# A change to a kernel

A Trainium2 kernel in Tile for eight cores. Each change is traced through the code before it is run; then its result is given, and at the end why.

## The inputs

From the reference program:

~~~python
kernel_name = 'mk_seq_preln_d1_jaxref_r8_99ad74'
_drawn_inputs = setup_float32
def setup_float32(seed: int=0):
    np.random.seed(seed)
    _w = jnp.asarray
    def _L0_attn_setup():
        import jax, jax.numpy as jnp
        import numpy as np
        import math
        HIDDEN = 512
        NUM_HEADS = 32
        HEAD_DIM = HIDDEN // NUM_HEADS
        SCALE = 1.0 / HEAD_DIM
        def _alibi_slopes(n_heads: int) -> np.ndarray:
            cp2 = 2 ** math.floor(math.log2(n_heads))
            base = 2 ** (-2 ** (-(math.log2(cp2) - 3)))
            slopes = base ** np.arange(1, cp2 + 1, dtype=np.float32)
            if cp2 != n_heads:
                extra_base = 2 ** (-2 ** (-(math.log2(2 * cp2) - 3)))
                n_rem = min(cp2, n_heads - cp2)
                extra = extra_base ** np.arange(1, 1 + 2 * n_rem, 2, dtype=np.float32)
                slopes = np.concatenate([slopes, extra])
            return slopes.astype(np.float32)
        key = jax.random.key(0)
        k1, k2, k3, k4, k5 = jax.random.split(key, 5)
        B, S = (2, 256)
        return {'hidden_states': jax.random.normal(k1, (B, S, HIDDEN), dtype=jnp.float32), 'w_attn': jax.random.normal(k2, (HIDDEN, 3 * HIDDEN), dtype=jnp.float32) * 0.02, 'b_attn': jnp.zeros((3 * HIDDEN,), dtype=jnp.float32), 'w_proj': jax.random.normal(k3, (HIDDEN, HIDDEN), dtype=jnp.float32) * 0.02, 'b_proj': jnp.zeros((HIDDEN,), dtype=jnp.float32)}
    _L0_attn_in = _L0_attn_setup()
    def _L0_ffn_setup():
        import jax, jax.numpy as jnp
        import numpy as np
        HIDDEN = 512
        INTER = 1376
        key = jax.random.key(0)
        k0, k1, k2, k3 = jax.random.split(key, 4)
        scale_h = 1.0 / np.sqrt(HIDDEN)
        scale_i = 1.0 / np.sqrt(INTER)
        return {'x': jax.random.normal(k0, (4, 32, HIDDEN), dtype=jnp.float32), 'w_gate': jax.random.normal(k1, (INTER, HIDDEN), dtype=jnp.float32) * scale_h, 'w_up': jax.random.normal(k2, (INTER, HIDDEN), dtype=jnp.float32) * scale_h, 'w_down': jax.random.normal(k3, (HIDDEN, INTER), dtype=jnp.float32) * scale_i}
    _L0_ffn_in = _L0_ffn_setup()
    _d = {'L0_attn_hidden_states': _L0_attn_in['hidden_states'], 'L0_attn_w_attn': _L0_attn_in['w_attn'], 'L0_attn_b_attn': _L0_attn_in['b_attn'], 'L0_attn_w_proj': _L0_attn_in['w_proj'], 'L0_attn_b_proj': _L0_attn_in['b_proj'], 'L0_ffn_w_gate': _L0_ffn_in['w_gate'], 'L0_ffn_w_up': _L0_ffn_in['w_up'], 'L0_ffn_w_down': _L0_ffn_in['w_down']}
    _x0 = _d['L0_attn_hidden_states']
    _d['L0_attn_hidden_states'] = jax.random.normal(jax.random.fold_in(jax.random.key(0), 1), (4, 512, 512), dtype=_x0.dtype)
    del _x0
    return _d
def setup_float32(seed=0):
    import zlib
    import numpy as np
    out = dict(_drawn_inputs(seed))
    spreads = {'L0_attn_b_attn': (0.0, 0.1), 'L0_attn_b_proj': (0.0, 0.1)}
    factors = {}
    for name, (base, spread) in spreads.items():
        noise = np.random.default_rng([zlib.crc32(name.encode()), seed]).standard_normal(out[name].shape)
        drawn = base * np.exp(spread * noise) if base else spread * noise
        out[name] = jnp.asarray(drawn.astype(out[name].dtype))
    for name, factor in factors.items():
        out[name] = (out[name] * factor).astype(out[name].dtype)
    return out
def setup_inputs():
    return {k: jnp.asarray(v).astype(jnp.bfloat16) for k, v in setup_float32(0).items()}
~~~

## The kernel

This version passes the check below.

~~~python
import numpy as np
import ml_dtypes
import concourse.bass as bass
import concourse.tile as tile
from concourse import mybir
from concourse.kernels.custom_comms.operand import get_peer_info
from concourse.libnrt import PhysicalAddress, logical_to_physical_core_id
F32 = mybir.dt.float32
BF16 = mybir.dt.bfloat16
ACT = mybir.ActivationFunctionType
ALU = mybir.AluOpType
PSUM = bass.MemoryType.PSUM
ENG = mybir.EngineType
S, H, NH, HD, P = 512, 512, 32, 16, 128
NL = 16
NIT = 11
VC = 18
EPS = 1e-5
GROUP = [list(range(8))]
KTS = ((0, 1), (2, 3, 0, 1))
def input_shard_spec():
    batch = ("core_a", "core_b")
    return {
        "L0_attn_hidden_states": (batch, None, None),
        "L0_ffn_w_gate": (None, batch),
        "L0_ffn_w_up": (None, batch),
        "L0_ffn_w_down": (batch, None),
    }
def _decay_table():
    slopes = (2.0 ** (-0.25)) ** np.arange(1, NH + 1, dtype=np.float64)
    p = np.arange(P)
    tab = np.zeros((2, P, 4, NL), dtype=np.float64)
    for par in range(2):
        for d in range(4):
            tab[par, :, d, :] = np.exp(slopes[None, NL * par : NL * par + NL] * (p[:, None] - 64 - 128 * d))
    return tab.astype(np.float32)
def _head_masks():
    m = np.zeros((P, 2), dtype=np.float32)
    for p in range(P):
        m[p, (p // 16) % 2] = 1.0 / 16.0
    return m
def vidx(d, kt):
    return (0, 4, 7, 9)[d] + kt
def peer(arm, rank):
    dst = PhysicalAddress.from_phys(
        logical_to_physical_core_id(arm.logical - arm.logical % 8 + rank, 0), node_id=arm.pa.node_id
    )
    info = get_peer_info(arm.pa, dst)
    return {"pid": info.peer_pid, "routing_id": info.peer_routing_id, "dma_engine_mask": info.peer_dma_mask}
def lanes(arm, rank):
    return bin(peer(arm, rank)["dma_engine_mask"]).count("1")
def kernel(tc, ins, outs):
    nc = tc.nc
    out = outs[0]
    x = ins["L0_attn_hidden_states"]
    w_attn, b_attn = ins["L0_attn_w_attn"], ins["L0_attn_b_attn"]
    w_proj, b_proj = ins["L0_attn_w_proj"], ins["L0_attn_b_proj"]
    w_gate, w_up, w_down = ins["L0_ffn_w_gate"], ins["L0_ffn_w_up"], ins["L0_ffn_w_down"]
    ident_d = nc.inline_tensor(np.eye(P, dtype=np.float32).astype(ml_dtypes.bfloat16), name="identc")
    hm_d = nc.inline_tensor(_head_masks(), name="hmc")
    decay_d = nc.inline_tensor(_decay_table(), name="decayc")
    with (
        tc.tile_pool(name="const", bufs=1) as cp,
        tc.tile_pool(name="work", bufs=2) as wp,
        tc.tile_pool(name="prob", bufs=6) as pp,
        tc.tile_pool(name="psc", bufs=2, space=PSUM) as psc,
        tc.tile_pool(name="psa", bufs=2, space=PSUM) as psa,
        tc.tile_pool(name="psv", bufs=2, space=PSUM) as psv,
    ):
        xt = cp.tile([P, 4, H], BF16, name="xt")
        xv = x[0].rearrange("(t p) h -> t p h", p=P)
        for t in range(4):
            (nc.sync if t % 2 == 0 else nc.scalar).dma_start(out=xt[:, t, :], in_=xv[t])
        ident = cp.tile([P, P], BF16, name="ident")
        nc.scalar.dma_start(out=ident[:], in_=ident_d[:])
        par = nc.sync.snap(nc.sync.partition_id() % 2)
        wq = cp.tile([P, 4, 3, 2 * P], BF16, name="wq")
        wq_v = w_attn.rearrange("(k p) (j two c) -> two p k j c", p=P, j=3, two=2)
        wg_n = cp.tile([P, 6, P], BF16, name="wg_n")
        wu_n = cp.tile([P, 6, P], BF16, name="wu_n")
        wd_n = cp.tile([P, 768], BF16, name="wd_n")
        bqk_b = cp.tile([P, 2, 2], BF16, name="bqk_b")
        bqk_v = b_attn.rearrange("(j two c p) -> two p j c", j=3, two=2, p=P)
        bvr = cp.tile([P, 2 * P], BF16, name="bvr")
        nc.gpsimd.memset(bvr[:], 0.0)
        wtab = cp.tile([P, 4, NL], F32, name="wtab")
        for j in (1, 0):
            nc.sync.dma_start(out=wq[:, :, j, :], in_=wq_v[bass.ds(par, 1), :, :, j, :].squeeze(0))
        with nc.allow_non_contiguous_dma(reason="small bias"):
            for j in range(2):
                nc.sync.dma_start(out=bqk_b[:, j, :], in_=bqk_v[bass.ds(par, 1), :, j, :].squeeze(0))
        nc.sync.dma_start(out=wq[:, :, 2, :], in_=wq_v[bass.ds(par, 1), :, :, 2, :].squeeze(0))
        nc.sync.dma_start(out=bvr[0:1, :], in_=b_attn[bass.ds(2 * H + 256 * par, 256)].unsqueeze(0))
        nc.sync.dma_start(out=wtab[:], in_=decay_d[bass.ds(par, 1)].squeeze(0))
        nc.sync.dma_start(out=wg_n[:], in_=w_gate[bass.ds(par * 608, 768), :].rearrange("(m p) h -> p m h", p=P))
        nc.sync.dma_start(out=wu_n[:], in_=w_up[bass.ds(par * 608, 768), :].rearrange("(m p) h -> p m h", p=P))
        nc.sync.dma_start(out=wd_n[:], in_=w_down[:, bass.ds(par * 608, 768)])
        xres = cp.tile([P, 2, H], BF16, name="xres")
        nc.sync.dma_start(
            out=xres[:], in_=x[0].rearrange("(c two p) h -> two p c h", two=2, p=P)[bass.ds(par, 1)].squeeze(0)
        )
        wpj = cp.tile([P, 4, H], BF16, name="wpj")
        nc.sync.dma_start(out=wpj[:], in_=w_proj.rearrange("(k p) h -> p k h", p=P))
        hm = cp.tile([P, 2], F32, name="hm")
        nc.gpsimd.dma_start(out=hm[:], in_=hm_d[:])
        bpr = cp.tile([P, H], BF16, name="bpr")
        nc.gpsimd.memset(bpr[:], 0.0)
        nc.gpsimd.dma_start(out=bpr[0:1, :], in_=b_proj[:].unsqueeze(0))
        mhalf = cp.tile([P, 2], F32, name="mhalf")
        nc.vector.memset(mhalf[:], -0.5)
        warm = cp.tile([P, 512], BF16, name="warm")
        nc.vector.memset(warm[:], 0.0)
        scr = cp.tile([P, 2], F32, name="scr")
        nc.scalar.activation(out=scr[:], in_=mhalf[:], func=ACT.Exp)
        e0 = cp.tile([P, P], BF16, name="e0")
        nc.vector.memset(e0[:], 0.0)
        nc.vector.memset(e0[0:1, :], 1.0)
        vp = cp.tile([P, 10, NL, VC], BF16, name="vp")
        nc.gpsimd.memset(vp[:, :, :, 17:18], 1.0)
        wall = cp.tile([P, 8, 1536], BF16, name="wall")
        wdn = cp.tile([P, 8, 768], BF16, name="wdn")
        xatt = [cp.tile([P, 2, 2, P], BF16, name=f"xatt{c}") for c in range(2)]
        yall = [cp.tile([P, 8, H], BF16, name="yall0")] + [cp.tile([P, 8, H // 2], BF16, name=f"yall1{h}") for h in range(2)]
        att = [cp.tile([P, 2, 2, P], BF16, name=f"att{c}") for c in range(2)]
        wu = psa.tile([P, 512], F32, name="wu", tag="acc")
        for _ in range(11):
            nc.tensor.matmul(wu[:], lhsT=warm[:, 0:P], rhs=warm[:], start=True, stop=True)
        xnT = cp.tile([P, 4, S], BF16, name="xnT")
        xns = []
        for u in range(2):
            mv = wp.tile([P, 2, 2], F32, name="mv", tag="mva")
            for t in range(2):
                st = wp.tile([P, 6], F32, name="st", tag="sta")
                nc.vector.bn_stats(out=st[:], in_=xt[:, 2 * u + t, :])
                nc.vector.bn_aggr(out=mv[:, t, :], in_=st[:])
            rs = wp.tile([P, 2], F32, name="rs", tag="rsa")
            nc.vector.tensor_scalar_add(out=rs[:], in0=mv[:, :, 1], scalar1=EPS)
            nc.gpsimd.tensor_tensor(out=rs[:], in0=rs[:], in1=mhalf[:], op=ALU.pow)
            xns.append((mv, rs))
        def transpose_x(tt, pool, tag):
            mv, rs = xns[tt // 2]
            t = tt % 2
            xn = wp.tile([P, H], BF16, name="xn", tag="xn")
            nc.vector.tensor_scalar(
                out=xn[:], in0=xt[:, tt, :], scalar1=mv[:, t, 0:1], scalar2=rs[:, t : t + 1],
                op0=ALU.subtract, op1=ALU.mult,
            )
            pt = pool.tile([P, 4, P], BF16, name="pt", tag=tag)
            for k in range(4):
                nc.tensor.transpose(pt[:, k, :], xn[:, k * P : (k + 1) * P], ident[:])
            nc.scalar.copy(out=xnT[:, :, tt * P : (tt + 1) * P], in_=pt[:])
        bqk = cp.tile([P, 2, 2], F32, name="bqk")
        qm = cp.tile([P, 2, 4, 2, P], BF16, name="qm")
        kT = cp.tile([P, 2, S], BF16, name="kT")
        def qk_proj(u, i):
            pq = psa.tile([P, 2, 256], F32, name="pq", tag="acc")
            toks = slice(256 * u, 256 * u + 256)
            for j in (1, 0):
                for k in range(4):
                    nc.tensor.matmul(
                        pq[:, j, :], lhsT=wq[:, k, j, i * P : (i + 1) * P], rhs=xnT[:, k, toks], start=k == 0, stop=k == 3
                    )
            nc.scalar.activation(out=kT[:, i, toks], in_=pq[:, 1, :], func=ACT.Identity, bias=bqk[:, 1, i : i + 1])
            for hh in range(2):
                nc.vector.tensor_scalar(
                    out=qm[:, i, 2 * u : 2 * u + 2, hh, :],
                    in0=pq[:, 0, :].rearrange("p (t q) -> p t q", t=2),
                    scalar1=bqk[:, 0, i : i + 1],
                    scalar2=hm[:, hh : hh + 1],
                    op0=ALU.add,
                    op1=ALU.mult,
                )
        def v_proj(kt):
            pv = psa.tile([P, 2 * P], F32, name="pvp", tag="acc")
            for k in range(4):
                nc.tensor.matmul(
                    pv[:], lhsT=xnT[:, k, kt * P : (kt + 1) * P], rhs=wq[:, k, 2, :], start=k == 0, stop=False
                )
            nc.tensor.matmul(pv[:], lhsT=e0[:], rhs=bvr[:], start=False, stop=True)
            for d in range(4 - kt):
                nc.vector.tensor_tensor(
                    out=vp[:, vidx(d, kt), :, 0:16],
                    in0=pv[:].rearrange("p (h d) -> p h d", h=NL),
                    in1=wtab[:, d, :].unsqueeze(2).to_broadcast([P, NL, 16]),
                    op=ALU.mult,
                )
        mine = cp.tile([P, 1536], BF16, name="mine")
        mined = cp.tile([P, 768], BF16, name="mined")
        def weight_prep(j):
            src = (wg_n, wu_n, wd_n)[j]
            pt = psa.tile([P, 6, P], BF16, name="wt", tag="acc")
            for m in range(6):
                blk = src[:, m, :] if j < 2 else src[:, m * P : (m + 1) * P]
                nc.tensor.transpose(pt[:, m, :], blk, ident[:])
            dst = mine[:, j * 768 : (j + 1) * 768] if j < 2 else mined[:]
            nc.vector.tensor_copy(out=dst, in_=pt[:].rearrange("p m q -> p (m q)"))
        def weight_send(cc, dst, src, sem, local):
            inc = cc.remote_dma_broadcast_einops(
                dst[:], src[:], remote_sem=sem, repeat="R p f -> S p R f", local_sem=local
            )
            cc.wait_inc(sem, inc, acquire=[dst[:]])
        def scores(c, i, kt):
            t0 = max(kt, 2 * c)
            n = 2 * P * (2 * c + 2 - t0)
            pts = []
            sc = [psc.tile([P, 2, 512], F32, name="sc", tag="sc") for _ in range(2)]
            for g in range(4):
                rows = slice(32 * g, 32 * g + 32)
                nc.tensor.matmul(
                    sc[g // 2][:, g % 2, 0:n],
                    lhsT=kT[rows, i, kt * P : (kt + 1) * P],
                    rhs=qm[rows, i, t0 : 2 * c + 2, :, :],
                    start=True,
                    stop=True,
                )
            for u in range(2):
                pt = pp.tile([P, 2, 512], BF16, name="pt", tag="pt")
                nc.scalar.activation(out=pt[:, :, 0:n], in_=sc[u][:, :, 0:n], func=ACT.Exp)
                if kt >= 2 * c:
                    dg = pt[:, :, 0 : 2 * P].rearrange("p r (a q) -> p r a q", q=P)
                    nc.gpsimd.affine_select(
                        out=dg, in_=dg, pattern=[[0, 2], [0, 2], [1, P]], compare_op=ALU.is_ge, fill=0.0,
                        base=0, channel_multiplier=-1,
                    )
                pts.append(pt)
            return pts
        def attend(c, i, kt, pts, pv):
            t0 = max(kt, 2 * c)
            for g in range(4):
                for hh in range(2):
                    h = 2 * g + hh
                    for t in range(t0, 2 * c + 2):
                        o = (t - t0) * 2 * P + hh * P
                        nc.tensor.matmul(
                            pv[:, t - 2 * c, h, :],
                            lhsT=pts[g // 2][:, g % 2, o : o + P],
                            rhs=vp[:, vidx(t - kt, kt), 8 * i + h, :],
                            start=kt == KTS[c][0] and g == 0 and hh == 0 and t == t0,
                            stop=kt == KTS[c][-1] and g == 3 and hh == 1 and t == 2 * c + 1,
                        )
        def normalize(c, i, pv):
            rd = wp.tile([P, 2, 8], F32, name="rd", tag="rd")
            nc.vector.reciprocal(out=rd[:], in_=pv[:, :, :, 16])
            nc.vector.tensor_tensor(
                out=att[c][:, :, i, :].rearrange("p t (h d) -> p t h d", d=HD),
                in0=pv[:, :, :, 0:HD],
                in1=rd[:].unsqueeze(3).to_broadcast([P, 2, 8, HD]),
                op=ALU.mult,
            )
        def exchange(cc, c, parts, sem, local):
            n = 0
            for arm in tc.SwitchCoreId([ENG.Pool], n=128):
                r = arm.logical % 8
                pr = r % 2
                to = peer(arm, r ^ 1)
                n = 0
                for i in parts:
                    cc.remote_dma(xatt[c][:, pr, i, :], att[c][:, 1 - pr, i, :], remote_sem=sem, local_sem=local, **to)
                    n += lanes(arm, r ^ 1)
                for i in parts:
                    nc.gpsimd.tensor_copy(out=xatt[c][:, pr, i, :], in_=att[c][:, pr, i, :])
                cc.wait_inc(
                    local, n, acquire_for_writing=[att[c][:, 1 - pr, i, :] for i in parts], block_collective=True
                )
            cc.wait_inc(sem, n, acquire=[xatt[c][:, h, i, :] for h in range(2) for i in parts])
        def send_out(cc, piece, y, sem, local, rows, cols, queues):
            dst = yall[piece]
            for arm in tc.SwitchCoreId([ENG.Pool] + [q.engine for q in queues], n=128):
                r = arm.logical % 8
                to = peer(arm, 0)
                cc.remote_dma(dst[:, r, :], y[:], remote_sem=sem, local_sem=local, **to)
                cc.wait_inc(local, lanes(arm, 0), acquire_for_writing=[y[:]], block_collective=True)
                if r == 0:
                    tot = 0
                    for s in range(8):
                        pa = PhysicalAddress.from_phys(
                            logical_to_physical_core_id(arm.logical + s, 0), node_id=arm.pa.node_id
                        )
                        tot += bin(get_peer_info(pa, arm.pa).peer_dma_mask).count("1")
                    cc.wait_inc(sem, tot, acquire=[dst[:]])
                    for b in range(4):
                        queues[b % len(queues)].dma_start(
                            out=out[b, rows, cols].rearrange("(two p) h -> p two h", two=2),
                            in_=dst[:, 2 * b : 2 * b + 2, :],
                        )
        def post(cc, c, pool, tag, width):
            po = psa.tile([P, 512], F32, name="po", tag="acc")
            nc.tensor.matmul(po[:], lhsT=ident[:], rhs=xres[:, c, :], start=True, stop=False)
            nc.tensor.matmul(po[:], lhsT=e0[:], rhs=bpr[:], start=False, stop=False)
            pt = psa.tile([P, 4, P], BF16, name="ptp", tag="acc")
            attnT = wp.tile([P, 4, P], BF16, name="attnT", tag="attnT")
            for i in range(2):
                for h in range(2):
                    nc.tensor.transpose(pt[:, 2 * h + i, :], xatt[c][:, h, i, :], ident[:])
            nc.vector.tensor_copy(out=attnT[:], in_=pt[:])
            for k in range(4):
                nc.tensor.matmul(po[:], lhsT=attnT[:, k, :], rhs=wpj[:, k, :], start=False, stop=k == 3)
            yield
            st = wp.tile([P, 6], F32, name="st", tag="stb")
            mv = wp.tile([P, 2], F32, name="mv", tag="mvb")
            rs = wp.tile([P, 1], F32, name="rs", tag="rsb")
            xn = wp.tile([P, H], BF16, name="xn2", tag="xn2")
            nc.vector.bn_stats(out=st[:], in_=po[:])
            nc.vector.bn_aggr(out=mv[:], in_=st[:])
            nc.vector.tensor_scalar_add(out=rs[:], in0=mv[:, 1:2], scalar1=EPS)
            nc.gpsimd.tensor_tensor(out=rs[:], in0=rs[:], in1=mhalf[:, 0:1], op=ALU.pow)
            nc.vector.tensor_scalar(
                out=xn[:], in0=po[:], scalar1=mv[:, 0:1], scalar2=rs[:, 0:1], op0=ALU.subtract, op1=ALU.mult
            )
            x1 = wp.tile([P, H], F32, name="x1", tag="x1")
            nc.vector.tensor_copy(out=x1[:], in_=po[:])
            yield
            pt = psa.tile([P, 4, P], BF16, name="pt2", tag="acc")
            for k in range(4):
                nc.tensor.transpose(pt[:, k, :], xn[:, k * P : (k + 1) * P], ident[:])
            x2T = wp.tile([P, 4, P], BF16, name="x2T", tag="x2T")
            nc.vector.tensor_copy(out=x2T[:], in_=pt[:])
            yield
            hT = wp.tile([P, NIT, P], BF16, name="hT", tag="hT")
            for b0 in range(0, NIT, width):
                nb = min(width, NIT - b0)
                pg = pool.tile([P, 2, width, P], F32, name="pg", tag=tag)
                for j in range(2):
                    for b in range(nb):
                        it = b0 + b
                        half, m = (0, it) if it < 5 else (1, it - 5)
                        for k in range(4):
                            o = j * 768 + m * P
                            nc.tensor.matmul(
                                pg[:, j, b, :],
                                lhsT=wall[:, 2 * k + half, o : o + P],
                                rhs=x2T[:, k, :],
                                start=k == 0,
                                stop=k == 3,
                            )
                    if j == 0:
                        yield
                th = wp.tile([P, 4, P], F32, name="th", tag="th")
                nc.scalar.activation(out=th[:, 0:nb, :], in_=pg[:, 0, 0:nb, :], func=ACT.Tanh, scale=0.5)
                nc.vector.scalar_tensor_tensor(
                    out=th[:, 0:nb, :], in0=th[:, 0:nb, :], scalar=1.0, in1=pg[:, 0, 0:nb, :], op0=ALU.add, op1=ALU.mult
                )
                nc.vector.tensor_tensor(out=hT[:, b0 : b0 + nb, :], in0=th[:, 0:nb, :], in1=pg[:, 1, 0:nb, :], op=ALU.mult)
                yield
            ncol = 1 if c == 0 else 2
            w = H // ncol
            for hcol in range(ncol):
                js = 4 // ncol
                pd = psa.tile([P, js, P], F32, name="pd", tag="acc")
                for it in range(NIT):
                    half, m = (0, it) if it < 5 else (1, it - 5)
                    nc.tensor.matmul(
                        pd[:],
                        lhsT=hT[:, it, :],
                        rhs=wdn[:].rearrange("p (j two) f -> p j two f", two=2)[
                            :, js * hcol : js * hcol + js, half, m * P : m * P + P
                        ],
                        start=it == 0,
                        stop=it == NIT - 1,
                    )
                    if it % 4 == 3 and c == 0:
                        yield
                y = wp.tile([P, w], BF16, name="y", tag=f"y{c}")
                nc.vector.scalar_tensor_tensor(
                    out=y[:], in0=pd[:].rearrange("p j q -> p (j q)"), scalar=0.5, in1=x1[:, hcol * w : hcol * w + w],
                    op0=ALU.mult, op1=ALU.add,
                )
                piece = c + hcol
                send_out(
                    cc, piece, y, cc.sems[5 + piece], cc.sems[13 + piece], slice(2 * c * P, (2 * c + 2) * P),
                    slice(hcol * w, hcol * w + w), [nc.sync, nc.scalar] if piece == 2 else [nc.sync],
                )
        def early(cc):
            transpose_x(2, psa, "acc")
            transpose_x(3, psa, "acc")
            yield
            qk_proj(1, 0)
            yield
            qk_proj(1, 1)
            yield
            v_proj(2)
            v_proj(3)
            yield
            for j in range(3):
                weight_prep(j)
                if j == 1:
                    weight_send(cc, wall, mine, cc.sems[0], cc.sems[8])
                yield
            weight_send(cc, wdn, mined, cc.sems[1], cc.sems[9])
            yield
        def pump(gen, n):
            for _ in range(n):
                if next(gen, "end") == "end":
                    return
        with tc.collective(
            replica_groups=GROUP,
            shared_outs=[wall[:], wdn[:], xatt[0][:], xatt[1][:]] + [t[:] for t in yall],
            sems=16,
        ) as cc:
            nc.gpsimd.tensor_copy(out=bqk[:], in_=bqk_b[:])
            transpose_x(0, psv, "pv")
            transpose_x(1, psv, "pv")
            qk_proj(0, 0)
            qk_proj(0, 1)
            for d in range(4):
                n = 4 - d
                v0 = vidx(d, 0)
                nc.gpsimd.tensor_copy(
                    out=vp[:, v0 : v0 + n, :, 16:17],
                    in_=wtab[:, d, :].unsqueeze(1).unsqueeze(3).to_broadcast([P, n, NL, 1]),
                )
            units = [(c, i, kt) for c in range(2) for i in range(2) for kt in KTS[c]]
            pend = scores(*units[0])
            v_proj(0)
            v_proj(1)
            filler = early(cc)
            pvs = {}
            for n, (c, i, kt) in enumerate(units):
                cur = pend
                if n == 3:
                    pump(filler, 1000)
                if n + 1 < len(units):
                    pend = scores(*units[n + 1])
                if (c, i) not in pvs:
                    pvs[c, i] = psv.tile([P, 2, 8, VC], F32, name="pv", tag="pv")
                attend(c, i, kt, cur, pvs[c, i])
                if n < 3:
                    pump(filler, 2)
                if kt == KTS[c][-1]:
                    normalize(c, i, pvs[c, i])
                    if c == 1:
                        if i == 0:
                            for s, (dst, src) in enumerate(((wall, mine), (wdn, mined))):
                                cc.wait_inc(
                                    cc.sems[8 + s], nc.gpsimd.remote_dma_broadcast_local_sem_inc,
                                    acquire_for_writing=[src[:]], block_collective=True,
                                )
                            nc.gpsimd.memset(
                                wdn[0:32].rearrange("p (j two) f -> p j two f", two=2)[:, :, 1, 0:128], 0.0
                            )
                        exchange(cc, 1, [i], cc.sems[3 + i], cc.sems[11 + i])
                    elif i == 1:
                        exchange(cc, 0, [0, 1], cc.sems[2], cc.sems[10])
                        filler = post(cc, 0, psa, "acc", 2)
                if n in (5, 6, 7):
                    pump(filler, 1)
                elif n >= 8:
                    pump(filler, 2)
            pump(filler, 1000)
            pump(post(cc, 1, psc, "sc", 4), 1000)
~~~

## The check

Each version is built for the chip and then run in the instruction-level simulator with its race detector on. The run must end, and the outputs must be finite and agree with the reference within bounds. A version can fail by a data race, a semaphore race, a deadlock, NaN or inf, wrong values, a read of memory that it has not written, or a refusal by the build. The simulator fills memory that was never written with NaN and refuses most reads of bytes that still belong to an earlier tile. Tile gives a tile its slot at its first write; tiles of one tag take their slots in the order in which the code first writes them, while other ready work may be reordered; a deadlock over slots is found when the kernel is built. The race detector takes semaphore waits and drains, with what follows from them, as order. Queue order serves between TensorE's matmuls and transposes, except in the row-tile case below; on another engine it does not order a compute instruction's write after an earlier compute instruction's read, whatever the distance. It also counts as data races, when nothing orders them, two engines on one PSUM bank and 32-partition quadrant, reads included; two matmuls from different row tiles of one tiling mode into one bank and quadrant; and two Pool instructions in which different Q7 cores both read or both write the same 16 partitions, the cores being counted from each operand's start partition. A wait on an engine's compute instruction covers its earlier compute instructions. Most reads of SBUF or PSUM bytes last written under another tensor's name are refused, padding included.

## Change 1, to the kernel above

~~~diff
--- before.py
+++ after.py
@@ -263,13 +263,16 @@
                     local, n, acquire_for_writing=[att[c][:, 1 - pr, i, :] for i in parts], block_collective=True
                 )
             cc.wait_inc(sem, n, acquire=[xatt[c][:, h, i, :] for h in range(2) for i in parts])
-        def send_out(cc, piece, y, sem, local, rows, cols, queues):
+        def send_out(cc, piece, y, sem, rows, cols, queues):
             dst = yall[piece]
-            for arm in tc.SwitchCoreId([ENG.Pool] + [q.engine for q in queues], n=128):
+            src_v = dst[:].rearrange("p (b two) h -> two p b h", two=2)
+            dst_v = out[:, rows, cols].rearrange("b (two p) h -> two p b h", two=2)
+            def store():
+                for two in range(2):
+                    queues[two].dma_start(out=dst_v[two], in_=src_v[two])
+            for arm in tc.SwitchCoreId([ENG.Pool] + ([ENG.SP] if piece == 0 else []), n=128):
                 r = arm.logical % 8
-                to = peer(arm, 0)
-                cc.remote_dma(dst[:, r, :], y[:], remote_sem=sem, local_sem=local, **to)
-                cc.wait_inc(local, lanes(arm, 0), acquire_for_writing=[y[:]], block_collective=True)
+                cc.remote_dma(dst[:, r, :], y[:], remote_sem=sem, **peer(arm, 0))
                 if r == 0:
                     tot = 0
                     for s in range(8):
@@ -278,24 +281,30 @@
                         )
                         tot += bin(get_peer_info(pa, arm.pa).peer_dma_mask).count("1")
                     cc.wait_inc(sem, tot, acquire=[dst[:]])
-                    for b in range(4):
-                        queues[b % len(queues)].dma_start(
-                            out=out[b, rows, cols].rearrange("(two p) h -> p two h", two=2),
-                            in_=dst[:, 2 * b : 2 * b + 2, :],
-                        )
-        def post(cc, c, pool, tag, width):
-            po = psa.tile([P, 512], F32, name="po", tag="acc")
+                    if piece == 0:
+                        store()
+                elif piece > 0:
+                    nc.gpsimd.memset(dst[:].bitcast(F32), 0.0)
+            if piece > 0:
+                store()
+        def post(cc, c, pp_, pg_, width):
+            pool, tag = pp_
+            po = pool.tile([P, 512], F32, name="po", tag=tag)
             nc.tensor.matmul(po[:], lhsT=ident[:], rhs=xres[:, c, :], start=True, stop=False)
             nc.tensor.matmul(po[:], lhsT=e0[:], rhs=bpr[:], start=False, stop=False)
-            pt = psa.tile([P, 4, P], BF16, name="ptp", tag="acc")
+            yield
+            pt = pool.tile([P, 4, P], BF16, name="ptp", tag=tag)
             attnT = wp.tile([P, 4, P], BF16, name="attnT", tag="attnT")
             for i in range(2):
                 for h in range(2):
-                    nc.tensor.transpose(pt[:, 2 * h + i, :], xatt[c][:, h, i, :], ident[:])
-            nc.vector.tensor_copy(out=attnT[:], in_=pt[:])
-            for k in range(4):
-                nc.tensor.matmul(po[:], lhsT=attnT[:, k, :], rhs=wpj[:, k, :], start=False, stop=k == 3)
-            yield
+                    nc.tensor.transpose(pt[:, 2 * i + h, :], xatt[c][:, h, i, :], ident[:])
+                eng = nc.vector.tensor_copy if i == 0 else nc.vector.tensor_copy
+                eng(out=attnT[:, 2 * i : 2 * i + 2, :], in_=pt[:, 2 * i : 2 * i + 2, :])
+            for i in range(2):
+                for h in range(2):
+                    nc.tensor.matmul(
+                        po[:], lhsT=attnT[:, 2 * i + h, :], rhs=wpj[:, 2 * h + i, :], start=False, stop=i + h == 2
+                    )
             st = wp.tile([P, 6], F32, name="st", tag="stb")
             mv = wp.tile([P, 2], F32, name="mv", tag="mvb")
             rs = wp.tile([P, 1], F32, name="rs", tag="rsb")
@@ -304,18 +313,23 @@
             nc.vector.bn_aggr(out=mv[:], in_=st[:])
             nc.vector.tensor_scalar_add(out=rs[:], in0=mv[:, 1:2], scalar1=EPS)
             nc.gpsimd.tensor_tensor(out=rs[:], in0=rs[:], in1=mhalf[:, 0:1], op=ALU.pow)
-            nc.vector.tensor_scalar(
-                out=xn[:], in0=po[:], scalar1=mv[:, 0:1], scalar2=rs[:, 0:1], op0=ALU.subtract, op1=ALU.mult
-            )
             x1 = wp.tile([P, H], F32, name="x1", tag="x1")
-            nc.vector.tensor_copy(out=x1[:], in_=po[:])
-            yield
-            pt = psa.tile([P, 4, P], BF16, name="pt2", tag="acc")
-            for k in range(4):
-                nc.tensor.transpose(pt[:, k, :], xn[:, k * P : (k + 1) * P], ident[:])
+            nc.scalar.copy(out=x1[:], in_=po[:])
+            yield
+            pt = pool.tile([P, 4, P], BF16, name="pt2", tag=tag)
             x2T = wp.tile([P, 4, P], BF16, name="x2T", tag="x2T")
-            nc.vector.tensor_copy(out=x2T[:], in_=pt[:])
-            yield
+            for hf in range(2):
+                eng = nc.vector if hf == 0 else nc.gpsimd
+                cols = slice(256 * hf, 256 * hf + 256)
+                eng.tensor_scalar(
+                    out=xn[:, cols], in0=x1[:, cols], scalar1=mv[:, 0:1], scalar2=rs[:, 0:1],
+                    op0=ALU.subtract, op1=ALU.mult,
+                )
+                for k in (2 * hf, 2 * hf + 1):
+                    nc.tensor.transpose(pt[:, k, :], xn[:, k * P : (k + 1) * P], ident[:])
+                nc.vector.tensor_copy(out=x2T[:, 2 * hf : 2 * hf + 2, :], in_=pt[:, 2 * hf : 2 * hf + 2, :])
+            yield
+            pool, tag = pg_
             hT = wp.tile([P, NIT, P], BF16, name="hT", tag="hT")
             for b0 in range(0, NIT, width):
                 nb = min(width, NIT - b0)
@@ -367,8 +381,8 @@
                 )
                 piece = c + hcol
                 send_out(
-                    cc, piece, y, cc.sems[5 + piece], cc.sems[13 + piece], slice(2 * c * P, (2 * c + 2) * P),
-                    slice(hcol * w, hcol * w + w), [nc.sync, nc.scalar] if piece == 2 else [nc.sync],
+                    cc, piece, y, cc.sems[5 + piece], slice(2 * c * P, (2 * c + 2) * P),
+                    slice(hcol * w, hcol * w + w), [nc.sync, nc.scalar if piece == 2 else nc.sync],
                 )
         def early(cc):
             transpose_x(2, psa, "acc")
@@ -381,12 +395,7 @@
             v_proj(2)
             v_proj(3)
             yield
-            for j in range(3):
-                weight_prep(j)
-                if j == 1:
-                    weight_send(cc, wall, mine, cc.sems[0], cc.sems[8])
-                yield
-            weight_send(cc, wdn, mined, cc.sems[1], cc.sems[9])
+            weight_prep(2)
             yield
         def pump(gen, n):
             for _ in range(n):
@@ -395,13 +404,18 @@
         with tc.collective(
             replica_groups=GROUP,
             shared_outs=[wall[:], wdn[:], xatt[0][:], xatt[1][:]] + [t[:] for t in yall],
-            sems=16,
+            sems=13,
         ) as cc:
             nc.gpsimd.tensor_copy(out=bqk[:], in_=bqk_b[:])
             transpose_x(0, psv, "pv")
             transpose_x(1, psv, "pv")
+            units = [(c, i, kt) for c in range(2) for i in range(2) for kt in KTS[c]]
             qk_proj(0, 0)
+            pend = scores(*units[0])
             qk_proj(0, 1)
+            weight_prep(0)
+            weight_prep(1)
+            weight_send(cc, wall, mine, cc.sems[0], cc.sems[8])
             for d in range(4):
                 n = 4 - d
                 v0 = vidx(d, 0)
@@ -409,8 +423,6 @@
                     out=vp[:, v0 : v0 + n, :, 16:17],
                     in_=wtab[:, d, :].unsqueeze(1).unsqueeze(3).to_broadcast([P, n, NL, 1]),
                 )
-            units = [(c, i, kt) for c in range(2) for i in range(2) for kt in KTS[c]]
-            pend = scores(*units[0])
             v_proj(0)
             v_proj(1)
             filler = early(cc)
@@ -435,16 +447,22 @@
                                     cc.sems[8 + s], nc.gpsimd.remote_dma_broadcast_local_sem_inc,
                                     acquire_for_writing=[src[:]], block_collective=True,
                                 )
+                        exchange(cc, 1, [i], cc.sems[3 + i], cc.sems[11 + i])
+                        if i == 0:
                             nc.gpsimd.memset(
                                 wdn[0:32].rearrange("p (j two) f -> p j two f", two=2)[:, :, 1, 0:128], 0.0
                             )
-                        exchange(cc, 1, [i], cc.sems[3 + i], cc.sems[11 + i])
                     elif i == 1:
                         exchange(cc, 0, [0, 1], cc.sems[2], cc.sems[10])
-                        filler = post(cc, 0, psa, "acc", 2)
+                        weight_send(cc, wdn, mined, cc.sems[1], cc.sems[9])
+                        filler = post(cc, 0, (psa, "acc"), (psa, "acc"), 2)
                 if n in (5, 6, 7):
                     pump(filler, 1)
                 elif n >= 8:
-                    pump(filler, 2)
+                    pump(filler, 1)
+            last = post(cc, 1, (psv, "pv"), (psc, "sc"), 4)
+            pump(last, 1)
+            pump(filler, 4)
+            pump(last, 1)
             pump(filler, 1000)
-            pump(post(cc, 1, psc, "sc", 4), 1000)
+            pump(last, 1000)
~~~

### Trace

1. Hunks in order.
- `send_out`: loses `local`, its wait and the per-batch stores. It gains views `src_v`/`dst_v` and `store()`. Pieces 1 and 2 store on every core, with a Pool memset of `yall[1..2]` on cores other than 0.
- `post`: takes two (pool, tag) pairs, has a new yield after the residual matmuls, reorders `attnT`, makes `x1` on ScalarE, and normalizes half on VectorE and half on Pool.
- Call sites: `sems=13`, and the `send_out` call has fewer arguments.
- `early`: keeps only `weight_prep(2)`.
- Prologue: `scores(*units[0])` is moved up, as are `weight_prep(0)`, `weight_prep(1)` and the `wall` send.
- Loop: the `wdn` memset follows `exchange(1,[0])`, the `wdn` send follows `exchange(0)`, and pump counts change.

2. Semaphores. Indices used are 0, 1 (weight remote), 2, 3, 4 (exchange remote), 5, 6, 7 (`5 + piece`), 8, 9 (weight local), and 10, 11, 12 (exchange local). The highest is 12, so 13 suffice. No two purposes share an index, so each wait can be met only by its own increments.

3. Does dropping `acquire_for_writing=[y[:]]` let `y` be overwritten while its DMA reads it? Tag `y0` has one tile, and `y1` has two (hcol 0, 1) over `bufs=2`. No slot of either tag is written twice. Arrival is still counted: core 0 executes `cc.wait_inc(sem, tot, acquire=[dst[:]])`, with `tot` summed over 8 senders. Whether the collective's exit demands a local semaphore is not printed.

4. Store geometry. `dst` is [128, 8, w]. `src_v[two]` is [128, 4, w], with slot 2b+two at index b. `dst_v[two]` is rows `rows.start + 128*two + p` of batch b. The old form put slot 2b+two at the same rows. For piece 1, w = 256 and both sides are [128, 4, 256]. Partitions stay in dim 0 of the SBUF side, as the Trainium skill requires for DMA. `queues` now always has two entries.

5. Who writes `dst` before the common store? On core 0, eight remote DMAs followed by the Pool wait do. On cores 1 to 7 nobody sends there, since all sends go to `peer(arm, 0)`, but `elif piece > 0` runs `nc.gpsimd.memset(dst[:].bitcast(F32), 0.0)`, covering all 8*256 bf16 as 8*128 fp32 words. Every arm therefore ends with `dst` written or acquired on Pool, and the store after the switch is a tracked read of it. Does the memset race a remote write? None targets those cores. Could Tile hold the memset behind the un-awaited send, which names the same tile? `exchange` has the same shape: `xatt[c][:, pr, i, :]` is named by `remote_dma`, then written locally before any wait. The zeros go to cores 1 to 7's own `out`, which the old kernel left unwritten; the result is taken from core 0.

6. Engine lists. Piece 0 stores inside the arm on `nc.sync` twice, and SP is listed. Pieces 1 and 2 have only Pool work inside the arms, so `[ENG.Pool]` covers them. The ScalarE queue of piece 2 is used outside the switch.

7. `post` matmul indices. `attnT` slot 2i+h holds `xatt[c][:, h, i, :]` transposed, i.e. columns 256h+128i, which is `wpj` block 2h+i. The code pairs exactly those. The sequence (0,0), (0,1), (1,0), (1,1) sets `stop` when i+h==2, only at the last. The group opened by the `ident` matmul stays open over a yield; does another start clear its bits? `po` owns its bank, and the transposes go to `ptp` in another bank.

8. Shared bank inside `ptp` and `pt2`. VectorE copies slots 0-1 while TensorE may write slots 2-3 of the same bank, which would be a conflict if unordered. Tile serializes same-bank pairs of different engines within one tensor, so the second transposes wait. The same holds for `bn_stats` (VectorE) against `nc.scalar.copy` (ScalarE), both reading `po`.

9. The Pool half: `eng.tensor_scalar` reads `x1`, `mv` and `rs`, all SBUF, and writes `xn`. The Trainium skill bars Pool from PSUM; no operand is there. `x1` is written by ScalarE before both halves. All operands start at partition 0, so each Q7 core handles its own 16 partitions.

10. PSUM slots. `psv`/`pv` first writes: two transposes, `pv00`, `pv01`, `pv10`, `pv11`, then `po`, `ptp`, `pt2` of c=1. `po` takes the slot freed by `normalize(1,0)`, and `ptp` the one freed by `normalize(1,1)`. `pt2` follows the `attnT` copies, which free `ptp` without needing `pt2`. For c=0 in `psa`, `po` and `ptp` fill two slots, and `pt2` waits on `attnT` only. During `pump(last,1)`, `pump(filler,4)`, `pump(last,1)`, the last post touches only `psv`. Its `pg` in `psc` and `pd` in `psa` come after `pump(filler, 1000)`. No cycle forms.

11. SBUF tags of interleaved posts: `attnT`, `stb`, `mvb`, `rsb`, `xn2`, `x1`, `x2T` and `hT` have one tile per post, two in all, over `bufs=2`. `th` of c=1 starts after c=0 has finished.

12. Prologue. Unit (0,0,0) reads `kT` i=0 block 0 and `qm` i=0 tiles 0-1, all written by `qk_proj(0, 0)`. `weight_prep(0)` and `weight_prep(1)` fill both halves of `mine` (1536 columns) before `weight_send`. Could the Pool wait for `wall` deadlock across cores? Each core's send precedes its wait, and its inputs need `wg_n`, `wu_n`, `ident`, PE, VectorE and `acc` slots freed by VectorE and ScalarE. The Pool work these need (`rs`, `bqk` and the load of `hm`) comes earlier.

13. `early` now has six stages. n=0 takes transposes and `qk_proj(1,0)`, n=1 takes `qk_proj(1,1)` and V, n=2 takes `weight_prep(2)`; n=3 drains it. So `mined` is full before the `wdn` send after `exchange(0)` at n=3. The local wait on `sems[9]` comes at n=7, after that send.

14. The `wdn` memset must precede the `pd` reads and follow arrival. Arrival is acquired at n=3 and the memset is at n=7. Filler pumps at n=5..11 make 7 of the 15 yields before `pd` (3 + 6*2), so every reader is traced after the memset. The overlap zeroed, 32 rows of odd blocks, is unchanged. `xatt[1]` is acquired at n=7 and n=11, before the last post's second pump.

15. Weighing: no fault followed from the printed lines. The riskiest new access is the all-core `store()` reading `dst`, closed by the memset on cores 1 to 7 and the acquire on core 0. Residual doubt lies in a `remote_dma` without a local semaphore and in ordering across the switch. A pass is forecast.

Verdict before the run: it passes the check (chance of passing: 81 in 100).

### Result

The version passed the check.

## Why change 1 passed

A near version read memory that it had not written, or went out of bounds:

~~~text
concourse.bass_interp.WorkerFailure: Worker process crashed during simulation: 3 (exit code 1), 4 (exit code 1), 5 (exit code 1), 6 (exit code 1), 7 (exit code 1), 8 (exit code 1)
Worker 3 raised RuntimeError: Attempt to read data for sbuf tensor yall0_163 (id: 28) accessed memory that's uninitialized
(The other workers' errors are in this exception's `raised`, and on stderr.)
~~~

From that version to this one:

~~~diff
--- before.py
+++ after.py
@@ -266,5 +266,10 @@
         def send_out(cc, piece, y, sem, rows, cols, queues):
             dst = yall[piece]
-            for arm in tc.SwitchCoreId([ENG.Pool], n=128):
+            src_v = dst[:].rearrange("p (b two) h -> two p b h", two=2)
+            dst_v = out[:, rows, cols].rearrange("b (two p) h -> two p b h", two=2)
+            def store():
+                for two in range(2):
+                    queues[two].dma_start(out=dst_v[two], in_=src_v[two])
+            for arm in tc.SwitchCoreId([ENG.Pool] + ([ENG.SP] if piece == 0 else []), n=128):
                 r = arm.logical % 8
                 cc.remote_dma(dst[:, r, :], y[:], remote_sem=sem, **peer(arm, 0))
@@ -277,9 +282,10 @@
                         tot += bin(get_peer_info(pa, arm.pa).peer_dma_mask).count("1")
                     cc.wait_inc(sem, tot, acquire=[dst[:]])
-            for two in range(2):
-                queues[two].dma_start(
-                    out=out[:, rows, cols].rearrange("b (two p) h -> two p b h", two=2)[two],
-                    in_=dst[:].rearrange("p (b two) h -> two p b h", two=2)[two],
-                )
+                    if piece == 0:
+                        store()
+                elif piece > 0:
+                    nc.gpsimd.memset(dst[:].bitcast(F32), 0.0)
+            if piece > 0:
+                store()
         def post(cc, c, pp_, pg_, width):
             pool, tag = pp_
~~~

The change could most easily have broken at the new common store. On cores 1 to 7 nothing sends into `yall`: every send goes to `peer(arm, 0)`. A store issued by all cores therefore reads bytes that those cores never wrote.

The near version did this. Its store loop stood after the switch for every piece, with `in_=dst[:].rearrange(...)`. The simulator refused it on `yall0_163`, piece 0's buffer, as uninitialized; the message names worker 3 and lists 3 to 8.

The passing version differs in two ways. For piece 0 `store()` runs only under `if r == 0:` and `if piece == 0:`, with SP among the switch's engines, so no other core reads `yall[0]`. For pieces 1 and 2, `elif piece > 0: nc.gpsimd.memset(dst[:].bitcast(F32), 0.0)` fills the whole buffer on cores 1 to 7 before `if piece > 0: store()`.

On core 0 the eight pushes fill `dst`, and `cc.wait_inc(sem, tot, acquire=[dst[:]])` makes the later store wait for the full count; the call itself executes nothing. The deciding rule is in the message: a store's read of SBUF memory that was never written is refused. Pieces 1 and 2 of the near version were not shown failing, though the same lines left them unwritten.

On a chip. No chip run of this version is shown, and a pass in the simulator leaves that open.

The trace in hindsight. The forecast was right; step 5 decided it, naming the memset on cores 1 to 7.
False parts:
- Step 5, "followed by the Pool wait": without `block_collective=True` the `wait_inc` only declares a count, and the store itself waits.
- Step 3, "core 0 executes `cc.wait_inc`", and step 12, "Pool wait for `wall`": both make the same error. Neither holds an engine.
- Step 13, "six stages" and "n=3 drains it": `early` has five yields. The six `next` calls at n=0 to 2 exhaust it, so `mined` is filled at n=2 and the n=3 pump finds nothing.

Step 5 leaned partly on `exchange` having "the same shape" for the memset beside an un-awaited send. The pass settles in the simulator this doubt, the `remote_dma` without a local semaphore and the ordering across the switch.

To carry over. When a store of gathered data moves from one core's arm to all cores, check for each core and each buffer who writes the bytes before the read, since cores that receive nothing need a write of their own.
